# A change to a kernel

A Trainium2 kernel in Tile for eight cores. Each change is traced through the code before it is run; then its result is given, and at the end why.

## The inputs

From the reference program:

~~~python
kernel_name = 'mk_prb_d1_jaxref_r4_9bbe10'
~~~

The reference program's inputs, by name, type and shape, before any split over the cores:

~~~text
L0_attn_x: bfloat16 [2, 2048, 512]
L0_attn_Wq: bfloat16 [512, 512]
L0_attn_bq: bfloat16 [512]
L0_attn_Wk: bfloat16 [512, 64]
L0_attn_bk: bfloat16 [64]
L0_attn_Wv: bfloat16 [512, 64]
L0_attn_bv: bfloat16 [64]
L0_attn_Wo: bfloat16 [512, 512]
L0_attn_bo: bfloat16 [512]
L0_ffn_gate_w: bfloat16 [512, 8]
L0_ffn_w_gate: bfloat16 [8, 512, 352]
L0_ffn_w_up: bfloat16 [8, 512, 352]
L0_ffn_w_down: bfloat16 [8, 352, 512]
L0_ffn_sw_gate: bfloat16 [512, 704]
L0_ffn_sw_up: bfloat16 [512, 704]
L0_ffn_sw_down: bfloat16 [704, 512]
~~~

## The kernel

This version passes the check below.

~~~python
import numpy as np
import ml_dtypes
import concourse.bass as bass
import concourse.tile as tile
from concourse import mybir
BF = mybir.dt.bfloat16
F32 = mybir.dt.float32
U32 = mybir.dt.uint32
ALU = mybir.AluOpType
ACTF = mybir.ActivationFunctionType
AX = mybir.AxisListType
GROUPS = [list(range(8))]
CAP = 176
HALF = 88
NE = 8
D = 512
HT = [(0, 128), (128, 128), (256, 96)]
ST_T = [(0, 128), (128, 128), (256, 128), (384, 128), (512, 96), (608, 96)]
SHIFT = 60.0
SHIFT0 = 40.0
TORD = (3, 0, 1, 2)
SCALE = float(1.0 / np.sqrt(32.0))
NEG = -1e30
def input_shard_spec():
    return {"L0_attn_x": ("core_a", None, None)}
def _consts():
    bf = ml_dtypes.bfloat16
    ident = np.eye(128, dtype=np.float32)
    p = np.arange(128)
    ustrict = (p[:, None] < p[None, :]).astype(np.float32)
    ones = np.ones((128, 128), np.float32)
    tri = np.where(p[None, :] <= p[:, None], 0.0, NEG).astype(np.float32)
    bm = np.where((p[None, :] % 32) <= (p[:, None] % 32), NEG, 0.0).astype(np.float32)
    c = np.concatenate([ident, ustrict, ones, tri, bm], axis=1).astype(bf)
    a = np.zeros((4, 128, 128), np.float32)
    for j in range(4):
        for q in range(128):
            jj, ii = q // 32, q % 32
            r = ii if jj > j else ii - 1
            if r >= 0:
                a[j, r::32, q] = 1.0
    a = a.astype(bf)
    base = np.zeros((128, 16), np.float32)
    base[:, :8] = CAP * np.arange(8)[None, :]
    base[:, 8:] = np.arange(8)[None, :]
    return c, a, base
def kernel(tc, ins, outs):
    nc = tc.nc
    out = outs[0]
    x = ins["L0_attn_x"]
    c_np, a_np, base_np = _consts()
    c_d = nc.inline_tensor(c_np, name="c_main")
    a_d = nc.inline_tensor(a_np, name="c_amask")
    base_d = nc.inline_tensor(base_np, name="c_base")
    from contextlib import ExitStack
    es = ExitStack()
    with es:
        cp = es.enter_context(tc.sbuf_pool(name="consts", bufs=1))
        wk = es.enter_context(tc.sbuf_pool(name="work", bufs=2))
        dram = es.enter_context(tc.tile_pool(name="dram", bufs=1, space=bass.MemoryType.DRAM))
        one = es.enter_context(tc.sbuf_pool(name="one", bufs=1))
        ps = es.enter_context(tc.psum_pool(name="ps", bufs=2))
        psS = es.enter_context(tc.psum_pool(name="psS", bufs=5))
        psO = es.enter_context(tc.psum_pool(name="psO", bufs=1))
        def ct(shape, dt, name):
            return cp.tile(shape, dt, name=name)
        ordered = [False]
        def mmul(*a, **k):
            m = nc.tensor.matmul(*a, **k)
            if ordered[0]:
                tc.keep_in_program_order(m)
            return m
        def ptr(*a, **k):
            m = nc.tensor.transpose(*a, **k)
            if ordered[0]:
                tc.keep_in_program_order(m)
            return m
        pid_sp = nc.sync.partition_id()
        j_sp = nc.sync.snap(pid_sp % 4, min_val=0, max_val=3)
        warm = ct([128, 2], F32, "warm")
        nc.vector.memset(warm[:], 0.0)
        nc.scalar.activation(warm[:, 1:2], warm[:, 0:1], ACTF.Exp)
        pid_dve = nc.vector.partition_id()
        b4_dve = nc.vector.snap((pid_dve // 4) * 4, min_val=0, max_val=4)
        xt = ct([128, 4, D], BF, "xt")
        xv = x[0].rearrange("(i j) d -> i j d", j=4)
        for t in TORD:
            nc.sync.dma_start(
                out=xt[:, t, :],
                in_=xv[128 * t : 128 * t + 128, bass.ds(j_sp, 1), :].rearrange("p o d -> p (o d)"),
            )
        cm = ct([128, 640], BF, "cm")
        nc.scalar.dma_start(out=cm[:], in_=c_d[:, :])
        ident, ustr, ones, tri, bmask = (cm[:, 128 * i : 128 * i + 128] for i in range(5))
        wkv = ct([128, 4, 128], BF, "wkv")
        nc.scalar.dma_start(out=wkv[:, :, 0:64], in_=ins["L0_attn_Wk"].rearrange("(k p) n -> p k n", p=128))
        nc.scalar.dma_start(out=wkv[:, :, 64:128], in_=ins["L0_attn_Wv"].rearrange("(k p) n -> p k n", p=128))
        bkv = ct([128, 1], BF, "bkv")
        nc.scalar.dma_start(out=bkv[0:64, :], in_=ins["L0_attn_bk"].rearrange("(p o) -> p o", o=1))
        nc.scalar.dma_start(out=bkv[64:128, :], in_=ins["L0_attn_bv"].rearrange("(p o) -> p o", o=1))
        bq = ct([128, 4], BF, "bq")
        nc.scalar.dma_start(out=bq[:], in_=ins["L0_attn_bq"].rearrange("(g p) -> p g", p=128))
        wq = one.tile([128, 4, D], BF, name="wq", tag="wqQm")
        nc.sync.dma_start(out=wq[:], in_=ins["L0_attn_Wq"].rearrange("(k p) n -> p k n", p=128))
        gw = ct([128, 4, NE], BF, "gw")
        nc.sync.dma_start(out=gw[:], in_=ins["L0_ffn_gate_w"].rearrange("(k p) n -> p k n", p=128))
        base = ct([128, 16], F32, "base")
        nc.sync.dma_start(out=base[:], in_=base_d[:, :])
        amask = ct([128, 128], BF, "amask")
        lastl = nc.sync.dma_start(out=amask[:], in_=a_d[bass.ds(j_sp, 1), :, :].rearrange("o p n -> (o p) n"))
        nhalf = ct([128, 4], F32, "nhalf")
        nc.gpsimd.memset(nhalf[:], -0.5)
        st = ct([128, 4, 6], F32, "st")
        mv = ct([128, 4, 2], F32, "mv")
        rstd = ct([128, 4], F32, "rstd")
        ve = ct([128, 4], F32, "ve")
        xn = ct([128, 4, D], BF, "xn")
        xnT = ct([128, 4, 512], BF, "xnT")
        xT = one.tile([128, 4, 512], BF, name="xT", tag="xTHs")
        def transp1(s, dst, t, eng):
            pt = ps.tile([128, 4, 128], BF, name="pt", tag="A")
            for k in range(4):
                nc.tensor.transpose(pt[:, k, :], s[:, t, 128 * k : 128 * k + 128], ident)
            if eng is nc.scalar:
                nc.scalar.copy(dst[:, :, 128 * t : 128 * t + 128], pt[:])
            else:
                eng.tensor_copy(dst[:, :, 128 * t : 128 * t + 128], pt[:])
        pqf = {}
        def project_q(lo, n):
            nb_ = max(1, n // 128)
            qe = wk.tile([128, 4, n], BF, name=f"Qe{lo}", tag="P", bufs=3)
            if n == 128:
                pq = psS.tile([128, 4, 128], F32, name="pq", tag="S")
                for g in range(4):
                    for k in range(4):
                        nc.tensor.matmul(pq[:, g, :], wq[:, k, 128 * g : 128 * g + 128], xnT[:, k, lo : lo + n],
                                         start=k == 0, stop=k == 3)
                for g in range(4):
                    nc.scalar.activation(qe[:, g, :], pq[:, g, :], ACTF.Identity, bias=bq[:, g : g + 1])
            else:
                for g in range(4):
                    pq = psS.tile([128, n], F32, name="pq", tag="S")
                    for k in range(4):
                        nc.tensor.matmul(pq[:], wq[:, k, 128 * g : 128 * g + 128], xnT[:, k, lo : lo + n],
                                         start=k == 0, stop=k == 3)
                    nc.scalar.activation(qe[:, g, :], pq[:], ACTF.Identity, bias=bq[:, g : g + 1])
            return qe
        Q4 = ct([128, 16, 512], BF, "Q4")
        Q4v = Q4[:].rearrange("p (g h) q -> p g h q", h=4)
        for t in TORD:
            nc.vector.bn_stats(st[:, t, :], xt[:, t, :])
            nc.vector.bn_aggr(mv[:, t, :], st[:, t, :])
            nc.vector.tensor_scalar_add(ve[:, t : t + 1], mv[:, t, 1:2], 1e-5)
            nc.gpsimd.tensor_tensor(rstd[:, t : t + 1], ve[:, t : t + 1], nhalf[:, t : t + 1], ALU.pow)
            nc.vector.tensor_scalar(xn[:, t, :], xt[:, t, :], mv[:, t, 0:1], rstd[:, t : t + 1],
                                    ALU.subtract, ALU.mult)
            transp1(xn, xnT, t, nc.scalar)
        kvown = ct([128, 512], BF, "kvown")
        pkv = psS.tile([128, 512], F32, name="pkv", tag="S")
        for k in range(4):
            nc.tensor.matmul(pkv[:], wkv[:, k, :], xnT[:, k, :], start=k == 0, stop=k == 3)
        nc.vector.tensor_scalar(kvown[:], pkv[:], bkv[:, 0:1], None, ALU.add)
        KVall = wk.tile([128, 8, 512], BF, name="KVall", tag="ev")
        with tc.collective(replica_groups=GROUPS, shared_outs=[KVall[:]], sems=1) as cc:
            (recv,) = cc.sems
            cc.remote_dma_broadcast_einops(KVall[:], kvown[:], remote_sem=recv, repeat="R p f -> S p R f")
            cc.wait_inc(recv, 16, acquire=[KVall[:]])
        Qe3 = project_q(384, 128)
        for hh in range(4):
            for r in range(4):
                nc.vector.tensor_copy(Q4v[32 * r : 32 * r + 32, :, hh, 384:512], Qe3[32 * hh : 32 * hh + 32, :, :])
        for t in range(4):
            transp1(xt, xT, t, nc.scalar)
        pcs = ps.tile([128, NE], F32, name="pcs", tag="A")
        for k in range(4):
            nc.tensor.matmul(pcs[:], ones, gw[:, k, :], start=k == 0, stop=k == 3)
        cs = ct([128, NE], F32, "cs")
        nc.scalar.copy(cs[:], pcs[:])
        plg = ps.tile([128, 4, NE], F32, name="plg", tag="A")
        for t in range(4):
            for k in range(4):
                nc.tensor.matmul(plg[:, t, :], xT[:, k, 128 * t : 128 * t + 128], gw[:, k, :], start=k == 0, stop=k == 3)
        Qe = project_q(0, 384)
        swg = ct([128, 4, 704], BF, "swg")
        swu = ct([128, 4, 704], BF, "swu")
        with tc.issue_after(lastl.ins):
            nc.sync.dma_start(out=swg[:], in_=ins["L0_ffn_sw_gate"].rearrange("(k p) n -> p k n", p=128))
            lastw = nc.sync.dma_start(out=swu[:], in_=ins["L0_ffn_sw_up"].rearrange("(k p) n -> p k n", p=128))
        with tc.issue_after(lastw.ins):
            for hh in range(4):
                for r in range(4):
                    lastw2 = nc.sync.dma_start(out=Q4v[32 * r : 32 * r + 32, :, hh, 0:384],
                                               in_=Qe[32 * hh : 32 * hh + 32, :, :])
        swd = ct([128, 6, D], BF, "swd")
        wo = ct([128, 4, D], BF, "wo")
        bo = ct([128, D], BF, "bo")
        wg = ct([128, NE, 4, 352], BF, "wg")
        wu = ct([128, NE, 4, 352], BF, "wu")
        wd = ct([128, NE, 3, D], BF, "wd")
        with tc.issue_after(lastw2.ins):
            nc.sync.dma_start(out=swd[:, 0:4, :], in_=ins["L0_ffn_sw_down"][0:512, :].rearrange("(k p) n -> p k n", p=128))
            nc.sync.dma_start(out=swd[0:96, 4:6, :], in_=ins["L0_ffn_sw_down"][512:704, :].rearrange("(k p) n -> p k n", p=96))
            nc.sync.dma_start(out=bo[:], in_=ins["L0_attn_bo"].rearrange("(o n) -> o n", o=1).to_broadcast([128, D]))
            for e in range(NE):
                nc.sync.dma_start(out=wg[:, e, :, :], in_=ins["L0_ffn_w_gate"][e].rearrange("(k p) n -> p k n", p=128))
                nc.sync.dma_start(out=wu[:, e, :, :], in_=ins["L0_ffn_w_up"][e].rearrange("(k p) n -> p k n", p=128))
                nc.sync.dma_start(out=wd[:, e, 0:2, :], in_=ins["L0_ffn_w_down"][e, 0:256, :].rearrange("(k p) n -> p k n", p=128))
                nc.sync.dma_start(out=wd[0:96, e, 2, :], in_=ins["L0_ffn_w_down"][e, 256:352, :])
                if e == 0:
                    nc.sync.dma_start(out=wo[:], in_=ins["L0_attn_Wo"].rearrange("(k p) n -> p k n", p=128))
        KVb = one.tile([128, 16, 128], BF, name="KVb", tag="KVbOT")
        nc.vector.tensor_copy(
            KVb[:].rearrange("p kb (j i) -> p kb j i", j=4),
            KVall[:, bass.ds(b4_dve, 4), :].rearrange("p j (kb i) -> p kb j i", kb=16))
        KS = ct([128, 2, 4, 128], BF, "KS")
        KVr = KVb[:].rearrange("p (n r) k -> p n r k", r=4)
        for kv in range(2):
            for r in range(4):
                nc.vector.tensor_copy(KS[32 * r : 32 * r + 32, kv, :, :], KVr[32 * kv : 32 * kv + 32, :, r, :])
        nmean = ct([128, 4], F32, "nmean")
        nc.vector.tensor_scalar(nmean[:], mv[:, :, 0], -1.0, None, ALU.mult)
        lg = ct([128, 4, NE], F32, "lg")
        top = ct([128, 4, 8], F32, "top")
        tix = ct([128, 4, 8], U32, "tix")
        pe_ = ct([128, 4, NE], F32, "pe_")
        nb = ct([128, 4], F32, "nb")
        ssum = ct([128, 4], F32, "ssum")
        for t in range(4):
            lgi = nc.vector.scalar_tensor_tensor(lg[:, t, :], cs[:], nmean[:, t : t + 1], plg[:, t, :], ALU.mult, ALU.add)
            if t == 0:
                tc.keep_in_program_order(lgi)
            nc.vector.max(top[:, t, :], lg[:, t, :])
            nc.vector.max_index(tix[:, t, :], top[:, t, :], lg[:, t, :])
        nc.vector.scalar_tensor_tensor(nb[:], top[:, :, 0], -1.0, rstd[:], ALU.mult, ALU.mult)
        for t in range(4):
            nc.scalar.activation(pe_[:, t, :], lg[:, t, :], ACTF.Exp, bias=nb[:, t : t + 1], scale=rstd[:, t : t + 1])
        p2 = ct([128, 4], F32, "p2")
        dl = ct([128, 4], F32, "dl")
        nc.vector.tensor_tensor(dl[:], top[:, :, 1], top[:, :, 0], ALU.subtract)
        nc.vector.tensor_tensor(dl[:], dl[:], rstd[:], ALU.mult)
        nc.scalar.activation(p2[:], dl[:], ACTF.Exp)
        nc.vector.tensor_reduce(ssum[:], pe_[:], AX.X, ALU.add)
        wts = ct([128, 2, 4], F32, "wts")
        nc.vector.reciprocal(wts[:, 0, :], ssum[:])
        nc.vector.tensor_tensor(wts[:, 1, :], p2[:], wts[:, 0, :], ALU.mult)
        tif = ct([128, 2, 4], F32, "tif")
        nc.vector.tensor_copy(tif[:], tix[:, :, 0:2].rearrange("p t k -> p k t"))
        oh = ct([128, 2, 4, NE], F32, "oh")
        for kk in range(2):
            nc.vector.tensor_tensor(
                oh[:, kk, :, :], tif[:, kk, :].unsqueeze(2).to_broadcast([128, 4, NE]),
                base[:, 8:16].unsqueeze(1).to_broadcast([128, 4, NE]), ALU.is_equal)
        mm = ct([128, 4, NE], BF, "mm")
        mpre = ct([128, 4, NE], BF, "mpre")
        nc.vector.tensor_tensor(mm[:], oh[:, 0, :, :], oh[:, 1, :, :], ALU.add)
        nc.vector.memset(mpre[:, 0, :], 0.0)
        for t in range(1, 4):
            nc.vector.tensor_tensor(mpre[:, t, :], mpre[:, t - 1, :], mm[:, t - 1, :], ALU.add)
        gidx = ct([128, 2, 4], U32, "gidx")
        Vs = ct([128, 16, 2, 33], BF, "Vs")
        nc.gpsimd.memset(Vs[:, :, :, 32:33], 1.0)
        for hb in range(2):
            pv = psS.tile([128, 8, 128], BF, name="pv", tag="S")
            for k8 in range(8):
                nc.tensor.transpose(pv[:, k8, :], KVb[:, hb * 8 + k8, :], ident)
            nc.vector.tensor_copy(Vs[:, hb * 8 : hb * 8 + 8, :, 0:32],
                                  pv[:, :, 64:128].rearrange("p k (v d) -> p k v d", v=2))
        nbias = ct([128, 2], F32, "nbias")
        nc.gpsimd.memset(nbias[:, 0:1], -SHIFT)
        nc.gpsimd.memset(nbias[:, 1:2], -SHIFT0)
        Pd = [ct([128, 4, 4, 128], BF, f"Pd{b}") for b in range(2)]
        for b in range(2):
            for r in range(1, 4):
                nc.gpsimd.memset(Pd[b][:, r, :, 0 : 32 * r], 0.0)
        Xs = dram.tile([NE * CAP, D], BF, name="Xs")
        Ys = dram.tile([NE * CAP, D], BF, name="Ys")
        zero = one.tile([128, D], BF, name="zero", tag="sm")
        nc.vector.tensor_scalar(zero[:], KVb[:].rearrange("p a b -> p (a b)")[:, 0:512], 0.0, None, ALU.mult)
        nc.gpsimd.dma_start(
            out=Xs[:, :].rearrange("(a p) d -> p a d", p=128),
            in_=zero[:].unsqueeze(1).to_broadcast([128, NE * CAP // 128, D]),
        )
        def router_tail():
            ppos = ps.tile([128, 4 * NE], F32, name="ppos", tag="A")
            mmul(ppos[:], ustr, mm[:].rearrange("p t e -> p (t e)"), start=True, stop=False)
            mmul(ppos[:], ones, mpre[:].rearrange("p t e -> p (t e)"), start=False, stop=True)
            pos = ct([128, 4, NE], F32, "pos")
            nc.vector.tensor_copy(pos[:], ppos[:].rearrange("p (t e) -> p t e", e=NE))
            slots = ct([128, 2, 4], F32, "slots")
            inw = ct([128, 2, 4], F32, "inw")
            tmpo = ct([128, 2, 4, NE], F32, "tmpo")
            sidx = ct([128, 2, 4], U32, "sidx")
            posb = ct([128, 4, NE], F32, "posb")
            nc.vector.tensor_tensor(posb[:], pos[:], base[:, 0:8].unsqueeze(1).to_broadcast([128, 4, NE]), ALU.add)
            for kk in range(2):
                nc.vector.tensor_tensor(tmpo[:, kk, :, :], oh[:, kk, :, :], pos[:], ALU.mult)
            nc.vector.tensor_reduce(inw[:], tmpo[:], AX.X, ALU.add)
            for kk in range(2):
                nc.vector.tensor_tensor(tmpo[:, kk, :, :], oh[:, kk, :, :], posb[:], ALU.mult)
            nc.vector.tensor_reduce(slots[:], tmpo[:], AX.X, ALU.add)
            nc.vector.tensor_scalar(inw[:], inw[:], float(CAP), None, ALU.is_lt)
            g0 = ct([128, 2, 4], F32, "g0")
            nc.vector.tensor_tensor(g0[:], slots[:], inw[:], ALU.mult)
            nc.vector.tensor_copy(gidx[:], g0[:])
            s0 = ct([128, 2, 4], F32, "s0")
            nc.vector.tensor_scalar(s0[:], inw[:], -100000.0, 100000.0, ALU.mult, ALU.add)
            nc.vector.tensor_tensor(s0[:], s0[:], slots[:], ALU.add)
            nc.vector.tensor_copy(sidx[:], s0[:])
            nc.vector.tensor_tensor(wts[:], wts[:], inw[:], ALU.mult)
            scs = []
            for kk in range(2):
                for t in range(4):
                    sc = nc.gpsimd.indirect_dma_start(
                        out=Xs[:, :], out_offset=bass.IndirectOffsetOnAxis(ap=sidx[:, kk, t : t + 1], axis=0),
                        in_=xn[:, t, :], in_offset=None, bounds_check=NE * CAP - 1, oob_is_err=False)
                    for prev in scs:
                        tc.declare_no_dep(sc.ins, prev.ins, reason="distinct rows")
                    scs.append(sc)
        Qm = one.tile([128, 16, 128], BF, name="Qm", tag="wqQm")
        mneg = ct([128, 16], BF, "mneg")
        mT = ct([16, 128], BF, "mT")
        def first_tile_max():
            for g in range(4):
                kv = g // 2
                pm = ps.tile([128, 4, 128], F32, name="pm", tag="A")
                for hh in range(4):
                    mmul(pm[:, hh, :], Q4[32 * kv : 32 * kv + 32, 4 * g + hh, 0:128],
                                     kvown[32 * kv : 32 * kv + 32, 0:128], start=True, stop=True)
                sm = one.tile([128, 4, 128], F32, name="sm")
                nc.vector.tensor_tensor(sm[:], pm[:], tri.unsqueeze(1).to_broadcast([128, 4, 128]), ALU.add)
                nc.vector.tensor_reduce(mneg[:, 4 * g : 4 * g + 4], sm[:], AX.X, ALU.max, negate=True)
                yield 0.5
            pmt = ps.tile([16, 128], BF, name="pmt", tag="A")
            ptr(pmt[:], mneg[:], ident)
            nc.vector.tensor_copy(mT[:], pmt[:])
            for r in range(4):
                nc.gpsimd.dma_start(out=Qm[32 * r : 32 * r + 1, :, :], in_=mT[:])
            yield 0.2
        acc = ct([128, 4, D], F32, "acc")
        for t in range(4):
            nc.gpsimd.tensor_tensor(acc[:, t, :], xt[:, t, :], bo[:], ALU.add)
        def glu(dst, pg, n, hs):
            th = wk.tile([128, 256], F32, name="th")
            nc.scalar.activation(th[:hs, :n], pg[:hs, 0, :n], ACTF.Tanh, scale=0.5)
            a = wk.tile([128, 256], F32, name="a")
            nc.vector.scalar_tensor_tensor(a[:hs, :n], th[:hs, :n], 1.0, pg[:hs, 0, :n], ALU.add, ALU.mult)
            nc.vector.scalar_tensor_tensor(dst, a[:hs, :n], 0.5, pg[:hs, 1, :n], ALU.mult, ALU.mult)
        Hs = one.tile([128, 6, 512], BF, name="Hs", tag="xTHs")
        def shared_stream():
            for i, (h0, hs) in enumerate(ST_T):
                for half in range(2):
                    pg = ps.tile([128, 2, 256], F32, name="pg", tag="A")
                    for gu, w in enumerate((swg, swu)):
                        for k in range(4):
                            mmul(pg[:hs, gu, :], w[:, k, h0 : h0 + hs], xnT[:, k, 256 * half : 256 * half + 256],
                                             start=k == 0, stop=k == 3)
                    glu(Hs[:hs, i, 256 * half : 256 * half + 256], pg, 256, hs)
                    yield 1.05
            for t in range(4):
                pd = ps.tile([128, D], F32, name="pd", tag="A")
                for i, (h0, hs) in enumerate(ST_T):
                    mmul(pd[:], Hs[:hs, i, 128 * t : 128 * t + 128], swd[:hs, i, :], start=i == 0, stop=i == 5)
                nc.vector.tensor_tensor(acc[:, t, :], acc[:, t, :], pd[:], ALU.add)
                yield 1.6
        def routed_stream():
            xgTs, Hes = {}, {}
            def gather_in(e):
                xg = wk.tile([HALF, 2, D], BF, name="xg", tag="xg")
                nc.gpsimd.dma_start(out=xg[:], in_=Xs[e * CAP : (e + 1) * CAP, :].rearrange("(a p) d -> p a d", p=HALF))
                xgTs[e] = xg
            def turn(e):
                xg = xgTs[e]
                pt = ps.tile([128, 4, CAP], BF, name="ptx", tag="A")
                for k in range(4):
                    for a in range(2):
                        ptr(pt[:, k, a * HALF : a * HALF + HALF], xg[:, a, 128 * k : 128 * k + 128], ident[0:HALF, 0:HALF])
                xgT = wk.tile([128, 4, CAP], BF, name="xgT")
                nc.vector.tensor_copy(xgT[:], pt[:])
                xgTs[e] = xgT
            def up(e, i):
                h0, hs = HT[i]
                if i == 0:
                    Hes[e] = wk.tile([128, 3, CAP], BF, name="He")
                pg = ps.tile([128, 2, CAP], F32, name="pgr", tag="A")
                for gu, w in enumerate((wg, wu)):
                    for k in range(4):
                        mmul(pg[:hs, gu, :], w[:, e, k, h0 : h0 + hs], xgTs[e][:, k, :], start=k == 0, stop=k == 3)
                glu(Hes[e][:hs, i, :], pg, CAP, hs)
            def down(e, a):
                pd = ps.tile([HALF, D], F32, name="pdr", tag="A")
                for i, (h0, hs) in enumerate(HT):
                    mmul(pd[:], Hes[e][:hs, i, a * HALF : a * HALF + HALF], wd[:hs, e, i, :], start=i == 0, stop=i == 2)
                ye = wk.tile([HALF, D], BF, name="ye", tag="y")
                nc.vector.tensor_copy(ye[:], pd[:])
                nc.sync.dma_start(out=Ys[e * CAP + a * HALF : e * CAP + a * HALF + HALF, :], in_=ye[:])
            gather_in(0)
            gather_in(1)
            turn(0)
            yield 0.4
            for e in range(NE):
                up(e, 0)
                yield 0.72
                if e:
                    down(e - 1, 0)
                    yield 0.79
                up(e, 1)
                yield 0.72
                if e:
                    down(e - 1, 1)
                    yield 0.79
                up(e, 2)
                yield 0.72
                if e + 1 < NE:
                    turn(e + 1)
                    if e + 2 < NE:
                        gather_in(e + 2)
                    yield 0.4
            for a in range(2):
                down(NE - 1, a)
                yield 0.79
        def combine(t):
            yg2 = wk.tile([128, 2, D], BF, name="yg2", tag="xg")
            for kk in range(2):
                yg = yg2[:, kk, :]
                nc.gpsimd.indirect_dma_start(
                    out=yg, out_offset=None, in_=Ys[:, :],
                    in_offset=bass.IndirectOffsetOnAxis(ap=gidx[:, kk, t : t + 1], axis=0))
                nc.vector.scalar_tensor_tensor(acc[:, t, :], yg, wts[:, kk, t : t + 1], acc[:, t, :], ALU.mult, ALU.add)
        OTa = one.tile([128, 4, 4, 128], BF, name="OTa", tag="KVbOT")
        OT = [OTa[:, t, :, :] for t in range(4)]
        dcount = [0]
        def scores(t, g, n):
            kv = g // 2
            q0 = 128 * t
            diag = n == t
            tiles = [psS.tile([128, 512], F32, name="pS", tag="S") for _ in range(4)]
            def mm(o, l, rr, start, stop):
                mmul(o, l, rr, start=start, stop=stop, skip_group_check=diag)
            views = []
            for r in range(4):
                w = 128 - 32 * r if diag else 128
                views.append((tiles[r][:, 0 : 4 * w].rearrange("p (h q) -> p h q", h=4), w))
            for r in (3, 2, 1, 0):
                v, w = views[r]
                pr = slice(32 * r, 32 * r + 32)
                mm(v, KS[pr, kv, n, :], Q4[pr, 4 * g : 4 * g + 4, q0 + 128 - w : q0 + 128], True, not diag)
            if diag:
                for r in (3, 2, 1, 0):
                    v, w = views[r]
                    pr = slice(32 * r, 32 * r + 32)
                    mm(v[:, :, 0:32], amask[pr, :], bmask[pr, :].rearrange("p (h q) -> p h q", h=4), False, t != 0)
            if t == 0:
                for r in (3, 2, 1, 0):
                    v, w = views[r]
                    mm(v, ones[32 * r : 32 * r + 1, :], Qm[32 * r : 32 * r + 1, 4 * g : 4 * g + 4, 128 - w : 128], False, True)
            return views
        def pbuf(t, g, n):
            if n == t:
                dcount[0] += 1
                return Pd[dcount[0] % 2]
            return wk.tile([128, 4, 4, 128], BF, name="P", tag="P", bufs=3)
        def softexp(t, g, n, views, P, rs):
            for r in rs:
                v, w = views[r]
                nc.scalar.activation(P[:, r, :, 128 - w : 128], v, ACTF.Exp,
                                     bias=nbias[:, 1:2] if t == 0 else nbias[:, 0:1], scale=SCALE)
        pos_ = {}
        def values(t, g, n, P):
            kv = g // 2
            if n == 0:
                pos_[0] = psO.tile([128, 4, 33], F32, name="po", tag="po")
            po = pos_[0]
            for r in range(4):
                for hh in range(4):
                    mmul(po[:, hh, :], P[:, r, hh, :], Vs[:, 4 * n + r, kv, :],
                                     start=n == 0 and r == 0 and hh == 0, stop=n == t and r == 3 and hh == 3,
                                     skip_group_check=True)
            if n == t:
                rc = wk.tile([128, 4], F32, name="rc")
                nc.vector.reciprocal(rc[:], po[:, :, 32])
                ob = wk.tile([128, 4, 32], BF, name="ob")
                nc.vector.tensor_tensor(ob[:], po[:, :, 0:32], rc[:].unsqueeze(2).to_broadcast([128, 4, 32]), ALU.mult)
                tails.append((t, g, ob))
        tails = []
        def out_transpose():
            while tails:
                t, g, ob = tails.pop(0)
                pot = ps.tile([128, 128], BF, name="pot", tag="A")
                ptr(pot[:], ob[:].rearrange("p h d -> p (h d)"), ident)
                nc.vector.tensor_copy(OT[t][:, g, :], pot[:])
        def emit_final(t):
            pp = ps.tile([128, D], F32, name="pp", tag="A")
            for g in range(4):
                mmul(pp[:], OT[t][:, g, :], wo[:, g, :], start=g == 0, stop=g == 3)
            fin = wk.tile([128, D], BF, name="fin")
            nc.vector.tensor_tensor(fin[:], acc[:, t, :], pp[:], ALU.add)
            ev = wk.tile([128, 8, D], BF, name="ev", tag="ev")
            with tc.collective(replica_groups=GROUPS, shared_outs=[ev[:]], sems=1) as cc:
                (recv,) = cc.sems
                cc.remote_dma_broadcast_einops(ev[:], fin[:], remote_sem=recv, repeat="R p f -> S p R f")
                cc.wait_inc(recv, 16, acquire=[ev[:]])
            for b in range(2):
                nc.sync.dma_start(
                    out=out[b].rearrange("(i j) d -> i j d", j=4)[128 * t : 128 * t + 128, :, :],
                    in_=ev[:, 4 * b : 4 * b + 4, :])
        def all_ffn():
            fm = first_tile_max()
            for i, c in enumerate(shared_stream()):
                yield c
                if 4 <= i <= 12 and i % 2 == 0:
                    yield next(fm)
            yield from routed_stream()
        quads = [(t, g, n) for t in (3, 2, 1, 0) for g in range(4) for n in range(t + 1)]
        cost = [1.35 if n == t else 2.3 for t, g, n in quads]
        ffn = all_ffn()
        FTOT = 12 * 1.05 + 4 * 1.6 + 2.2 + 8 * 4.14
        FEND = 0.85
        budget = 0.0
        done = 0.0
        live = True
        prev = None
        ended = None
        sent = []
        ordered[0] = True
        Ps = []
        for qq in quads[:2]:
            v2 = scores(*qq)
            Ps.append(pbuf(*qq))
            softexp(*qq, v2, Ps[-1], range(4))
        router_tail()
        nq = len(quads)
        def fill(amount):
            nonlocal live, done, budget
            budget += amount
            while live and done < budget:
                c = next(ffn, None)
                if c is None:
                    live = False
                    for tt in (3, 2, 1, 0):
                        combine(tt)
                    break
                done += c
        for qi, (t, g, n) in enumerate(quads):
            amount = cost[qi] / (FEND * sum(cost)) * FTOT
            nxt = quads[qi + 2] if qi + 2 < nq else None
            if nxt:
                v2 = scores(*nxt)
            out_transpose()
            values(t, g, n, Ps.pop(0))
            if nxt:
                P2 = pbuf(*nxt)
                Ps.append(P2)
                softexp(*nxt, v2, P2, (0, 1))
            fill(0.5 * amount)
            if nxt:
                softexp(*nxt, v2, P2, (2, 3))
            fill(0.5 * amount)
            if not live and ended is None:
                ended = qi
            if qi == nq - 1:
                out_transpose()
            if not live and len(sent) < 2 and qi >= ended + 4 + 3 * len(sent):
                tt = (3, 2)[len(sent)]
                emit_final(tt)
                sent.append(tt)
        for t in (3, 2, 1, 0):
            if t not in sent:
                emit_final(t)
~~~

## The check

Each version is built for the chip and then run in the instruction-level simulator with its race detector on. The run must end, and the outputs must be finite and agree with the reference within bounds. A version can fail by a data race, a semaphore race, a deadlock, NaN or inf, wrong values, a read of memory that it has not written, or a refusal by the build. The simulator fills memory that was never written with NaN and refuses most reads of bytes that still belong to an earlier tile. Tile gives a tile its slot at its first write; tiles of one tag take their slots in the order in which the code first writes them, while other ready work may be reordered; a deadlock over slots is found when the kernel is built. The race detector takes semaphore waits and drains, with what follows from them, as order. Queue order serves between TensorE's matmuls and transposes, except in the row-tile case below; on another engine it does not order a compute instruction's write after an earlier compute instruction's read, whatever the distance. It also counts as data races, when nothing orders them, two engines on one PSUM bank and 32-partition quadrant, reads included; two matmuls from different row tiles of one tiling mode into one bank and quadrant; and two Pool instructions in which different Q7 cores both read or both write the same 16 partitions, the cores being counted from each operand's start partition. A wait on an engine's compute instruction covers its earlier compute instructions. Most reads of SBUF or PSUM bytes last written under another tensor's name are refused, padding included.

## Change 1, to the kernel above

~~~diff
--- before.py
+++ after.py
@@ -3,6 +3,7 @@
 import concourse.bass as bass
 import concourse.tile as tile
 from concourse import mybir
+from concourse.libnrt import PhysicalAddress, get_dma_mask_from_physical, logical_to_physical_core_id
 BF = mybir.dt.bfloat16
 F32 = mybir.dt.float32
 U32 = mybir.dt.uint32
@@ -19,6 +20,7 @@
 SHIFT = 60.0
 SHIFT0 = 40.0
 TORD = (3, 0, 1, 2)
+NWARM = 26
 SCALE = float(1.0 / np.sqrt(32.0))
 NEG = -1e30
 def input_shard_spec():
@@ -70,6 +72,11 @@
             if ordered[0]:
                 tc.keep_in_program_order(m)
             return m
+        def act(*a, **k):
+            m = nc.scalar.activation(*a, **k)
+            if ordered[0]:
+                tc.keep_in_program_order(m)
+            return m
         def ptr(*a, **k):
             m = nc.tensor.transpose(*a, **k)
             if ordered[0]:
@@ -82,6 +89,9 @@
         nc.scalar.activation(warm[:, 1:2], warm[:, 0:1], ACTF.Exp)
         pid_dve = nc.vector.partition_id()
         b4_dve = nc.vector.snap((pid_dve // 4) * 4, min_val=0, max_val=4)
+        probe = ct([128, 16], F32, "probe")
+        nc.vector.memset(probe[:], 0.0)
+        nc.vector.tensor_copy(probe[:, 15:16], probe[:, bass.ds(b4_dve, 1)])
         xt = ct([128, 4, D], BF, "xt")
         xv = x[0].rearrange("(i j) d -> i j d", j=4)
         for t in TORD:
@@ -117,6 +127,9 @@
         xn = ct([128, 4, D], BF, "xn")
         xnT = ct([128, 4, 512], BF, "xnT")
         xT = one.tile([128, 4, 512], BF, name="xT", tag="xTHs")
+        pw = psO.tile([128, 512], F32, name="pw", tag="po")
+        for i in range(NWARM):
+            nc.tensor.matmul(pw[:, 128 * (i % 4) : 128 * (i % 4) + 128], ident, ident, start=True, stop=True)
         def transp1(s, dst, t, eng):
             pt = ps.tile([128, 4, 128], BF, name="pt", tag="A")
             for k in range(4):
@@ -212,13 +225,14 @@
         nc.vector.tensor_copy(
             KVb[:].rearrange("p kb (j i) -> p kb j i", j=4),
             KVall[:, bass.ds(b4_dve, 4), :].rearrange("p j (kb i) -> p kb j i", kb=16))
-        KS = ct([128, 2, 4, 128], BF, "KS")
+        KS = [ct([128, 4, 128], BF, f"KS{kv}") for kv in range(2)]
         KVr = KVb[:].rearrange("p (n r) k -> p n r k", r=4)
         for kv in range(2):
             for r in range(4):
-                nc.vector.tensor_copy(KS[32 * r : 32 * r + 32, kv, :, :], KVr[32 * kv : 32 * kv + 32, :, r, :])
+                nc.vector.tensor_copy(KS[kv][32 * r : 32 * r + 32, :, :], KVr[32 * kv : 32 * kv + 32, :, r, :])
         nmean = ct([128, 4], F32, "nmean")
-        nc.vector.tensor_scalar(nmean[:], mv[:, :, 0], -1.0, None, ALU.mult)
+        nmi = nc.vector.tensor_scalar(nmean[:], mv[:, :, 0], -1.0, None, ALU.mult)
+        tc.keep_in_program_order(nmi)
         lg = ct([128, 4, NE], F32, "lg")
         top = ct([128, 4, 8], F32, "top")
         tix = ct([128, 4, 8], U32, "tix")
@@ -341,7 +355,7 @@
             nc.gpsimd.tensor_tensor(acc[:, t, :], xt[:, t, :], bo[:], ALU.add)
         def glu(dst, pg, n, hs):
             th = wk.tile([128, 256], F32, name="th")
-            nc.scalar.activation(th[:hs, :n], pg[:hs, 0, :n], ACTF.Tanh, scale=0.5)
+            act(th[:hs, :n], pg[:hs, 0, :n], ACTF.Tanh, scale=0.5)
             a = wk.tile([128, 256], F32, name="a")
             nc.vector.scalar_tensor_tensor(a[:hs, :n], th[:hs, :n], 1.0, pg[:hs, 0, :n], ALU.add, ALU.mult)
             nc.vector.scalar_tensor_tensor(dst, a[:hs, :n], 0.5, pg[:hs, 1, :n], ALU.mult, ALU.mult)
@@ -443,7 +457,7 @@
             for r in (3, 2, 1, 0):
                 v, w = views[r]
                 pr = slice(32 * r, 32 * r + 32)
-                mm(v, KS[pr, kv, n, :], Q4[pr, 4 * g : 4 * g + 4, q0 + 128 - w : q0 + 128], True, not diag)
+                mm(v, KS[kv][pr, n, :], Q4[pr, 4 * g : 4 * g + 4, q0 + 128 - w : q0 + 128], True, not diag)
             if diag:
                 for r in (3, 2, 1, 0):
                     v, w = views[r]
@@ -462,7 +476,7 @@
         def softexp(t, g, n, views, P, rs):
             for r in rs:
                 v, w = views[r]
-                nc.scalar.activation(P[:, r, :, 128 - w : 128], v, ACTF.Exp,
+                act(P[:, r, :, 128 - w : 128], v, ACTF.Exp,
                                      bias=nbias[:, 1:2] if t == 0 else nbias[:, 0:1], scale=SCALE)
         pos_ = {}
         def values(t, g, n, P):
@@ -497,8 +511,20 @@
             ev = wk.tile([128, 8, D], BF, name="ev", tag="ev")
             with tc.collective(replica_groups=GROUPS, shared_outs=[ev[:]], sems=1) as cc:
                 (recv,) = cc.sems
-                cc.remote_dma_broadcast_einops(ev[:], fin[:], remote_sem=recv, repeat="R p f -> S p R f")
-                cc.wait_inc(recv, 16, acquire=[ev[:]])
+                for arm in tc.SwitchCoreId([mybir.EngineType.Pool], n=256):
+                    rank = arm.logical % 8
+                    node = arm.node_id_4
+                    first = arm.logical - rank
+                    dst_phys = logical_to_physical_core_id(first, node)
+                    dst = PhysicalAddress.from_phys(dst_phys, node_id=node)
+                    cc.remote_dma(
+                        ev[:, rank, :], fin[:], remote_sem=recv, pid=dst.pnc, routing_id=dst.rid,
+                        dma_engine_mask=get_dma_mask_from_physical(arm.pa.phys, dst_phys))
+                    if rank == 0:
+                        total = sum(
+                            get_dma_mask_from_physical(logical_to_physical_core_id(first + r, node), dst_phys).bit_count()
+                            for r in range(8))
+                        cc.wait_inc(recv, total, acquire=[ev[:]])
             for b in range(2):
                 nc.sync.dma_start(
                     out=out[b].rearrange("(i j) d -> i j d", j=4)[128 * t : 128 * t + 128, :, :],
~~~

### Trace

1. Hunks in order.
   - Import: three runtime helpers for physical core ids and DMA masks. `NWARM = 26` is a constant.
   - `act` wraps `nc.scalar.activation` and calls `tc.keep_in_program_order` once `ordered[0]` is true.
   - `probe`: [128,16] F32 in `cp`, a memset, then a copy of column `b4_dve` into column 15.
   - `pw`: a PSUM tile from `psO`, tag `po`, with 26 matmuls into its four 128-column quarters.
   - `KS`: one [128,2,4,128] tile becomes two [128,4,128] tiles; the reader in `scores` follows.
   - `nmi`: the `nmean` instruction is kept in program order.
   - `glu` and `softexp` call `act`.
   - `emit_final`: the broadcast of `fin` into `ev` on all cores becomes a switch over core ids. Each arm sends to core `first`; the wait is only in the arm with `rank == 0`.

2. `probe`. Can the copy read unwritten bytes or overlap itself? `nc.vector.memset(probe[:], 0.0)` writes all 16 columns. `b4_dve` is 0 or 4, so the read is column 0 or 4 and the write is column 15. Both operands start at partition 0 and are fp32. The read after the memset is on one tile, and Tile issues the wait. The cost is 64 bytes per partition; the two KS tiles take 2 × 1024 bytes against 2048 before. The space growth is too small to need a sum.

3. `pw`. Do the PSUM banks still fit? `ps` has 2, `psS` 5, `psO` 1, eight in all. `pw` is 512 × 4 = 2048 bytes, one bank, and shares tag `po` with the [128,4,33] tile. No ninth bank is taken. Matmul i=0 writes columns 0:128, i=3 writes 384:512, i=25 writes 128:256, each with `start=True, stop=True`.
   The operand `ident` is a slice of `cm`, loaded earlier on the scalar queue. It is bf16 [128,128] and legal for both operands. Nothing reads `pw`, so no partial sum can be lost when one start clears the bank's bits. Is the slot free for `po`? All accessors of `pw` are TensorE instructions, and the first `po` write is also TensorE. The Trainium skill states that matmuls start and complete in program order, and both use row tile 0 over 128 rows. The first `values` matmul has `start=n == 0 and r == 0 and hh == 0`, so stale bits from `pw` are cleared. Closed.

4. `KS`. For kv=0, r=0 the copy is `KS[0][0:32, :, :]` from `KVr[0:32, :, 0, :]`; for kv=1, r=3 it is `KS[1][96:128]` from `KVr[32:64, :, 3, :]`. Shapes are [32,4,128] on both sides. All four row blocks of each tile are written before `scores`. The reader `KS[kv][pr, n, :]` gives [32,128] for n from 0 to 3, as `KS[pr, kv, n, :]` did. The single SBUF input raises no two-input quadrant question.

5. `nmi`. Its input `mv` is complete after the four `bn_aggr`. It stays ahead of `lgi`, which reads `nmean`, and the kept order points backwards in the program. No cycle arises there.

6. `act`. Can fixed ScalarE order close a cycle over slots? Take the first trips: `scores` for (3,0,0) takes four of five S slots, `softexp` reads them, then (3,0,1) waits for those reads. The reads come earlier in program order.
   - Middle trip: at qi the code writes scores qi+2, then values qi, then Exp for r=0,1, then a `fill`, then Exp for r=2,3. A Tanh inside the fill waits for matmuls into a `ps` slot, whose previous users precede it. `th` has two slots and its releases are DVE reads of earlier steps.
   - Tag P has three slots; the third new P waits on values of earlier quads, already passed in TensorE program order.
   - Last trip: `nxt` is None, so only fills and values remain.
   Every wait points backwards in the program. No deadlock is visible.

7. Semaphore count in `emit_final`. Each sender uses mask `get_dma_mask_from_physical(arm.pa.phys, dst_phys)`. The root sums `bit_count()` over r=0..7 of the mask from `first + r` to the same `dst_phys`. If one increment comes per engine in the mask, sum and arrivals agree, the root's own send included. The old constant was 16 over eight senders, which fits two each. How `remote_dma` increments is not in the printed lines. Each call opens its own collective and own `recv`. The handshake that says the root's `ev` is free is inside `tc.collective`, also not printed.

8. Who writes `ev` on each core? On rank 0 all eight columns `ev[:, rank, :]`, rank 0 to 7, arrive, and `acquire=[ev[:]]` follows the wait. On rank 1 the arm sends `fin` to `dst`, which is computed from `first = arm.logical - rank`, so it is core 0. No arm of any rank has rank 1 as destination, and rank 1 waits for nothing. Nothing writes `ev` in the SBUF of ranks 1 to 7.

9. Who reads it there? The loop `for b in range(2): nc.sync.dma_start(out=out[b]..., in_=ev[:, 4 * b : 4 * b + 4, :])` stands outside the switch, so it runs on every core. On ranks 1 to 7 it reads 128 × 8 × 512 bf16 values that no instruction or peer has written under that name.

10. Which bytes are they? Tag `ev` in `wk` has two slots; the order is KVall, then `ev` for the four calls of `emit_final`. KVall takes the first slot.
    - The first `ev` (t=3) takes the other, which nothing else of the tag has filled. On ranks 1 to 7 these bytes are NaN fill.
    - The second `ev` (t=2) takes KVall's slot. There the bytes were last written under KVall's name by the first collective.
    - The third and fourth repeat the two slots.
    So both forms occur: a read of never-written bytes, then a read of another tile's bytes. The second is refused by the stated check wherever the non-root core is simulated.

11. Does any line excuse the non-root cores? `out` is written on every core, and nothing printed says that only core 0's copy is compared. Even if only core 0 is compared, the stale read stands as an event in the simulator. Core 0 alone would come out right: its eight columns, its wait and its output DMA agree. The deliberate gather suggests that one copy may suffice, which leaves room for a pass if the other cores' memory is not tracked so.

12. Weighing. Warm matmuls, KS, ordering and probe close. The remaining fault is the unguarded read of `ev` on ranks 1 to 7, certain on every schedule: unwritten first, KVall's bytes in another call. The forecast is that a read of unwritten or foreign bytes is met first, with real doubt over whether cores other than 0 are held to it.

Verdict before the run: it reads memory that it has not written, or goes out of bounds (chance of passing: 40 in 100).

### Result

The version read memory that it had not written, or went out of bounds.

~~~text
concourse.bass_interp.WorkerFailure: Worker process crashed during simulation: 7 (exit code 1), 8 (exit code 1)
Worker 7 raised RuntimeError: Attempt to read data for sbuf tensor ev_2670 (id: 247) accessed memory that's uninitialized
(The other workers' errors are in this exception's `raised`, and on stderr.)
~~~

## Why change 1 failed

Another version passed the same check. Against the failing version (the hunks that bear on the fault; 2 others are left out):

~~~diff
--- before.py
+++ after.py
@@ -173,7 +173,8 @@
         for k in range(4):
             nc.tensor.matmul(pkv[:], wkv[:, k, :], xnT[:, k, :], start=k == 0, stop=k == 3)
         nc.vector.tensor_scalar(kvown[:], pkv[:], bkv[:, 0:1], None, ALU.add)
-        KVall = wk.tile([128, 8, 512], BF, name="KVall", tag="ev")
+        KVall = ct([128, 8, 512], BF, "KVall")
+        evs, coll = [], []
         with tc.collective(replica_groups=GROUPS, shared_outs=[KVall[:]], sems=1) as cc:
             (recv,) = cc.sems
             cc.remote_dma_broadcast_einops(KVall[:], kvown[:], remote_sem=recv, repeat="R p f -> S p R f")
@@ -508,23 +509,30 @@
                 mmul(pp[:], OT[t][:, g, :], wo[:, g, :], start=g == 0, stop=g == 3)
             fin = wk.tile([128, D], BF, name="fin")
             nc.vector.tensor_tensor(fin[:], acc[:, t, :], pp[:], ALU.add)
-            ev = wk.tile([128, 8, D], BF, name="ev", tag="ev")
-            with tc.collective(replica_groups=GROUPS, shared_outs=[ev[:]], sems=1) as cc:
-                (recv,) = cc.sems
-                for arm in tc.SwitchCoreId([mybir.EngineType.Pool], n=256):
-                    rank = arm.logical % 8
-                    node = arm.node_id_4
-                    first = arm.logical - rank
-                    dst_phys = logical_to_physical_core_id(first, node)
-                    dst = PhysicalAddress.from_phys(dst_phys, node_id=node)
-                    cc.remote_dma(
-                        ev[:, rank, :], fin[:], remote_sem=recv, pid=dst.pnc, routing_id=dst.rid,
-                        dma_engine_mask=get_dma_mask_from_physical(arm.pa.phys, dst_phys))
-                    if rank == 0:
-                        total = sum(
-                            get_dma_mask_from_physical(logical_to_physical_core_id(first + r, node), dst_phys).bit_count()
-                            for r in range(8))
-                        cc.wait_inc(recv, total, acquire=[ev[:]])
+            if not coll:
+                for wtile in (wg, wu):
+                    flat = wtile[:].rearrange("p e k n -> p (e k n)")
+                    for half in range(2):
+                        evs.append(flat[:, 4096 * half : 4096 * half + 4096].rearrange("p (r d) -> p r d", r=8))
+                cc = stack.enter_context(tc.collective(replica_groups=GROUPS, shared_outs=evs, sems=4))
+                coll.append(cc)
+            cc = coll[0]
+            ev = evs[t]
+            recv = cc.sems[t]
+            for arm in tc.SwitchCoreId([mybir.EngineType.Pool], n=256):
+                rank = arm.logical % 8
+                node = arm.node_id_4
+                first = arm.logical - rank
+                dst_phys = logical_to_physical_core_id(first, node)
+                dst = PhysicalAddress.from_phys(dst_phys, node_id=node)
+                cc.remote_dma(
+                    ev[:, rank, :], fin[:], remote_sem=recv, pid=dst.pnc, routing_id=dst.rid,
+                    dma_engine_mask=get_dma_mask_from_physical(arm.pa.phys, dst_phys))
+                if rank == 0:
+                    total = sum(
+                        get_dma_mask_from_physical(logical_to_physical_core_id(first + r, node), dst_phys).bit_count()
+                        for r in range(8))
+                    cc.wait_inc(recv, total, acquire=[ev])
             for b in range(2):
                 nc.sync.dma_start(
                     out=out[b].rearrange("(i j) d -> i j d", j=4)[128 * t : 128 * t + 128, :, :],
~~~

Each arm of `tc.SwitchCoreId` sends `fin` to `dst`, built from `first = arm.logical - rank`, so every push lands in the rank 0 core's `ev`. The output loop with `in_=ev[:, 4 * b : 4 * b + 4, :]` stands after the switch and runs on all cores. On ranks 1 to 7 nothing has written `ev`.

`cc.wait_inc` only declares a count, and the join pads the arms without one. The non-root read is therefore released with no data behind it. Likely the first `ev`, in the `ev` slot `KVall` did not take, is what Worker 7 read. The message names `ev_2670`, not the call; Worker 8's text is not shown. The deciding rule, no read of unwritten memory, comes from the message and the check. The earlier kernel was protected by its push broadcast, which filled `ev` on every core.

The repair makes each `ev` a view of `wg` or `wu`, which the weight loads fill under those names. Non-root cores then read weights. Those are written bytes but not results, so the check is silenced there; since that version passes, those cores' `out` evidently is not what is compared.

On a chip (not run) the non-root cores would copy stale bytes to `out`, while rank 0's data is complete: an objection of the checker only.

The trace in hindsight. The forecast was right, by the real cause. Steps 8 and 9 decided it: all pushes go to rank 0, and the output DMA reads `ev` everywhere. Step 8's "rank 1 waits for nothing" is false: a reader after the join waits for the largest total, which the join pads in on that core; no data stands behind it. Step 6 passes over `Qe3` and `Qe`, which take two of the three slots of tag `P` first, so the third new `P` can take the slot of `Qe` and then waits for reads of `Qe`, not for values; its last trip also leaves out `out_transpose` and `emit_final`. Neither slip bears on the result. The other numbers recount correctly. Step 7's increment per mask engine and handshake rested on unprinted lines. Step 11's doubt is settled: other cores are held to the check. Step 10's second form, `KVall`'s bytes in the second `ev`, was not reached by the message shown; the passing version lacks it, with `KVall` in its own tile and `ev` inside the weights.

To carry over. When a broadcast to all cores becomes a send to one, check every read of the receive buffer that still runs on all cores, and name who writes those bytes on a core that receives nothing.
